# Four normalized graph layers with attention and Laplacian terms over batches

A Trainium2 kernel in raw Bass, and a series of changes to it. Each change is traced through the code, then its result is given.

The kernel carries eight batches through four graph layers that share one adjacency matrix. `iterations` unrolls trips -1 to 2 and 7 to 9 around a `Fori` for trips 3 to 6, and the flags `nxt`, `cur`, `prev` and `last` let one trip work on four successive batches at different layers. PE multiplies fp16 high and low parts in three products and accumulates in PSUM: `r0` and `r1` hold two banks each, `av` three and `m7` one. Scalar makes the high parts (Vector makes those of the weights and of `sj`) and the Tanh and Exp steps, Vector makes the low parts and the statistics, Pool takes the inverse roots, and Sync moves the batches. Dependencies between engines are carried by named semaphores, most with a count per batch, and `Count.link` chains dependent Vector instructions through such a semaphore.

## The inputs

The reference program's inputs, by name, type and shape:

~~~text
x: float32 [8, 1024, 128]
adj: float32 [1024, 1024]
L0_gnn_weight: float32 [128, 128]
L0_gnn_bias: float32 [128]
L1_gnn_q: float32 [128, 128]
L1_gnn_k: float32 [128, 128]
L1_gnn_v: float32 [128, 128]
L2_gnn_g_w: float32 [257]
L2_gnn_g_b: float32 []
L2_gnn_weight: float32 [128, 128]
L2_gnn_bias: float32 [128]
L3_gnn_weight: float32 [3, 1, 128, 128]
L3_gnn_bias: float32 [1, 1, 128]
~~~

## The kernel

This version passes the check below. Parts that the changes do not touch are left out, as marked.

~~~python
import concourse.bass as bass
from concourse import mybir
from contextlib import ExitStack
import numpy as np
F32 = mybir.dt.float32
F16 = mybir.dt.float16
U32 = mybir.dt.uint32
ALU = mybir.AluOpType
ACT = mybir.ActivationFunctionType
AX = mybir.AxisListType
B, N, D = 8, 1024, 128
P = 128
C = N // P
HALF = 512
EPS = 1e-5
NORM_FLOOR = 1e-12
MIN_MAX = 1e-30
POW2_MASK = 0x7F800000
X_UP = 16.0
SUM_UP = 4096.0
SJ_UP = 1024.0
W_DOWN = 1.0 / 32
Q_DOWN = 1.0 / 4
ADJ_UP = 256.0
LAP_UP = 64.0
LO_UP = 2048.0
P_UP = 16.0
Y0_DOWN = 1.0 / 1024
Y2_DOWN = 1.0 / 1024
TANH_CAP = 8.0
ROOT, ARG, SHIFT = 5, 6, 7
LN_ARG = 5
LN_LINKS = 6
V_CHUNKS = 4
AVW = 130
RING = 4
AHEAD = 3
LAP_CHUNKS = ((0, 2), (2, 8))
class Count:
    def __init__(self, eng, sem, b, per):
        self.eng, self.sem, self.base, self.per, self.n = eng, sem, b * per, per, 0
    def mark(self, ins):
        ins.then_inc(self.sem, 1)
        self.n += 1
    def wait(self):
        self.eng.wait_ge(self.sem, self.base + self.n)
    def link(self, ins):
        self.mark(ins)
        self.wait()
    def end(self):
        assert self.n == self.per, (self.n, self.per)
def adj_resnorm(nc, x, adj, w0, b0, q, k, v, gw, gb, w2, b2, w3, b3, out):
    ctx = ExitStack()
    with ctx:
        def sb(name, shape, dt=F32):
            return ctx.enter_context(nc.sbuf_tensor(name, shape, dt))
        def ps(name, shape):
            return ctx.enter_context(nc.psum_tensor(name, shape, F32))
        def sem(name):
            return ctx.enter_context(nc.semaphore(name))
# ... lines 61 to 102 left out
        xq = sb("xq", [P, 2, N], F16)
        pq = sb("pq", [P, C, D])
        u = sb("u", [P, C, D])
        outb = sb("outb", [P, C, D])
        stats = sb("stats", [P, 5, C, 2, 3])
        pair = sb("pair", [P, C, 2])
        minus_half = sb("minus_half", [P, C])
        small = sb("small", [P, 5, 8, C])
        rsum, rinv = sb("rsum", [P, 9]), sb("rinv", [P, C])
        junk = att[:].rearrange("p r n -> p (r n)").bitcast(F16)
        dis_bc = pq[:].rearrange("p c d -> p (c d)")
        lap_f = u[:].rearrange("p c d -> p (c d)")
        lap_g = outb[:].rearrange("p c d -> p (c d)")
        r0 = ps("r0", [P, N])
        r1 = ps("r1", [P, N])
        av = ps("av", [P, 3, HALF])
        m7 = ps("m7", [P, HALF])
        r2 = av[:].rearrange("p a n -> p (a n)")[:, 0:N]
        def cd(ap):
            return ap.rearrange("p (c d) -> p c d", c=C)
# ... lines 123 to 130 left out
        S = {n_: sem(n_) for n_ in names}
        adj_in = [sem(f"adj_in{c}") for c in range(C)]
        block = ctx.enter_context(nc.Block())
        def half(h):
            return slice(h * HALF, (h + 1) * HALF)
        def chunk(c):
            return slice(c * P, (c + 1) * P)
        def half_chunks(h):
            return slice(h * C // 2, (h + 1) * C // 2)
        def is_first(i, n):
            return isinstance(i, int) and i == n
        def iterations(eng, body):
            body(-1, True, False, False, False)
            body(0, True, True, False, False)
            body(1, True, True, True, False)
            body(2, True, True, True, True)
            with eng.Fori(3, B - 1) as i:
                body(i, True, True, True, True)
            body(B - 1, False, True, True, True)
            body(B, False, False, True, True)
            body(B + 1, False, False, False, True)
        x_v = x.rearrange("b (c p) d -> b p c d", p=P)
        @block.sync
        def _(sp):
            sp.dma_start(x0[:], x_v[0]).then_inc(S["x_in"], 16)
            adj_v = adj.rearrange("(c p) m -> c p m", p=P)
            for c in range(C):
                sp.dma_start(adj_rows[:, c, :], adj_v[c]).then_inc(adj_in[c], 16)
            out_v = out.rearrange("b (c p) d -> b p c d", p=P)
            def body(i, nxt, cur, prev, last):
                if nxt and cur:
                    sp.wait_ge(S["e0"], i + 1)
                    sp.dma_start(x0[:], x_v[i + 1]).then_inc(S["x_in"], 16)
                if last:
                    sp.wait_ge(S["ln3_a"], i - 1)
                    sp.dma_start(out_v[i - 2], outb[:]).then_inc(S["stored"], 16)
# ... lines 167 to 169 left out
        def _(pool):
# ... lines 171 to 176 left out
            def inverse_root(dst, src):
                return nc.gpsimd.tensor_tensor(dst, src, minus_half[:], ALU.pow)
            def norm_root(k_, b):
                pool.wait_ge(S[f"ln{k_}"], LN_LINKS * b + LN_ARG)
                inverse_root(small[:, k_, ROOT], small[:, k_, ARG]).then_inc(S[f"ln{k_}_r"], 1)
            def body(i, nxt, cur, prev, last):
# ... lines 183 to 188 left out
                if is_first(i, -1):
                    pool.wait_ge(S["deg_ok"], C)
                    inverse_root(dis[:], deg[:]).then_inc(S["dis_ok"], 1)
                if nxt:
                    pool.wait_ge(S["e0_c"], 7 * (i + 2))
# ... lines 194 to 197 left out
        def _(act):
# ... lines 199 to 203 left out
            for dst, src in ((b0_bc[:], b0), (b2_bc[:], b2), (b3_bc[:], b3.rearrange("a b d -> (a b d)")),
                             (wj_bc[:], gw[0:D]), (wi_bc[:], gw[D:2 * D]), (wr_gb[:, 0:1], gw[2 * D:2 * D + 1]),
                             (wr_gb[:, 1:2], gb)):
                act.dma_start(dst, src.partition_broadcast(P)).then_inc(S["w_in"], 16)
            def copy(dst, src, scale=1.0, **more):
                return nc.scalar.activation(dst, src, ACT.Copy, scale=scale, **more)
            for c in range(C):
                act.wait_ge(S["tr"], c + 1)
                src = cd((r0, r1)[c % 2][:])
                copy(a_hi[:, :, chunk(c)], src, ADJ_UP).then_inc(S["adj_hi"], 1)
                copy(adjT[:, :, chunk(c)], src, LO_UP * P_UP).then_inc(S["adj_cp"], 1)
            def lap_hi_part(first, last_):
                for c in range(first, last_):
                    act.wait_ge(S["lap_st"], 2 * (c + 1))
                    copy(lap[:, 0, c, :], (lap_f, lap_g)[c % 2]).then_inc(S["lap_hi"], 1)
            def norm(k_, b, t, first):
                act.wait_ge(S[f"ln{k_}"], LN_LINKS * (b + 1))
                for j in range(first, C):
                    l_ = nc.scalar.activation(t[:, j], t[:, j], ACT.Identity, scale=small[:, k_, ROOT, j:j + 1],
                                              bias=small[:, k_, SHIFT, j:j + 1])
                l_.then_inc(S[f"ln{k_}_a"], 1)
            def body(i, nxt, cur, prev, last):
                t8 = i * C
                def y2_half(h):
                    act.wait_ge(S["y2_mm"], 2 * (i - 1) + h + 1)
                    if h == 0:
                        act.wait_ge(S["p0_mm"], 2 * (i + 1 if cur or nxt else B))
                    copy(yT[:, 0, half(h)], m7[:], Y2_DOWN).then_inc(S["y2_hi"], 1)
                def x0_hi():
                    act.wait_ge(S["x_st"], 5 * (i + 2))
                    if cur:
                        act.wait_ge(S["y0_mm"], 2 * (i + 1))
                    copy(x0s[:, 0], x0[:], xinv[:]).then_inc(S["x_hi"], 1)
                def p_hi_part(t):
                    act.wait_ge(S["pm"], t8 + t + 1)
                    if not (is_first(i, 0) and t < RING):
                        act.wait_ge(S["av_mm"], t8 + t - RING + 1)
                    s = t % RING
                    copy(p_hi[:, s], att[:, s], 1.0 / LO_UP).then_inc(S["ph"], 1)
                if cur:
                    for t in range(C):
                        s = t % RING
                        act.wait_ge(S["s_mm"], t8 + t + 1)
                        if not (is_first(i, 0) and t < RING):
                            act.wait_ge(S["pl"], t8 + t - RING + 1)
                        nc.scalar.activation(att[:, s], (r1, r0)[t % 2][:], ACT.Tanh, scale=c_tanh).then_inc(S["th"], 1)
                        act.wait_ge(S["th"], t8 + t + 1)
                        nc.scalar.activation(att[:, s], att[:, s], ACT.Exp, scale=TANH_CAP).then_inc(S["ex"], 1)
                        if t >= 1:
                            p_hi_part(t - 1)
                        if t == 4 and last:
                            norm(3, i - 2, outb, 0)
                        if t == 6 and prev:
                            y2_half(0)
                        if t == 5 and nxt:
                            x0_hi()
                    p_hi_part(C - 1)
                else:
                    if last:
                        norm(3, i - 2, outb, 0)
                    if prev:
                        y2_half(0)
                    if nxt:
                        x0_hi()
                if is_first(i, -1):
                    for c in range(C):
                        copy(junk[:, c * N:(c + 1) * N], adj_rows[:, c, :], accum_out=deg[:, c:c + 1]).then_inc(S["deg_ok"], 1)
                if prev:
                    y2_half(1)
                    norm(2, i - 1, x3, V_CHUNKS)
                if i in (-1, 0) if isinstance(i, int) else False:
                    lap_hi_part(*LAP_CHUNKS[i + 1])
                if nxt:
                    for h in range(2):
                        act.wait_ge(S["y0_mm"], 2 * (i + 1) + h + 1)
                        if prev and h == 0:
                            act.wait_ge(S["p2_mm"], i)
                        copy(yT[:, 0, half(h)], r1[:, half(h)], Y0_DOWN).then_inc(S["y0_hi"], 1)
                if prev:
                    for h in range(2):
                        act.wait_ge(S["x3t_mm"], 2 * (i - 1) + h + 1)
                        if last and h == 0:
                            act.wait_ge(S["o_mm"], i - 1)
                        copy(xq[:, 0, half(h)], r0[:, half(h)], X_UP).then_inc(S["x3t_hi"], 1)
                    for h in range(2):
                        act.wait_ge(S["r_mm"], 2 * (i - 1) + h + 1)
                        copy(gr[:, 0, half(h)], r2[:, half(h)], W_DOWN).then_inc(S["r_hi"], 1)
                    act.wait_ge(S["p_mm"], i)
                    if last:
                        act.wait_ge(S["q_lo"], 2 * (i - 1))
                    copy(pq[:], cd(r0[:]), W_DOWN * Q_DOWN).then_inc(S["p_cp"], 1)
                if cur:
                    norm(1, i, x2, 0)
                if nxt:
                    norm(0, i + 1, x1, V_CHUNKS)
                def q_hi(h):
                    act.wait_ge(S["q_ok"], 2 * (i - 1) + h + 1)
                    if h == 0:
                        act.wait_ge(S["u_mm"], i)
                    copy(cd(xq[:, 0])[:, half_chunks(h)], pq[:, half_chunks(h)]).then_inc(S["q_hi"], 1)
                if prev:
                    q_hi(0)
                if nxt:
                    for h in range(2):
                        act.wait_ge(S["x1t_mm"], 2 * (i + 1) + h + 1)
                        copy(x1T[:, 0, half(h)], r1[:, half(h)], X_UP).then_inc(S["x1t_hi"], 1)
                if prev:
                    q_hi(1)
                if nxt:
                    for h in range(2):
                        act.wait_ge(S["g_mm"], 2 * (i + 1) + h + 1)
                        if prev and h == 0:
                            act.wait_ge(S["t_mm"], 2 * i)
                        copy(gr[:, 0, half(h)], r2[:, half(h)], W_DOWN).then_inc(S["g_hi"], 1)
                    for h in range(2):
                        act.wait_ge(S["v_mm"], 2 * (i + 1) + h + 1)
                        if cur and h == 0:
                            act.wait_ge(S["av_mm"], C * (i + 1))
                        copy(vhi[:, half_chunks(h), 0:D], cd(r1[:])[:, half_chunks(h)], W_DOWN).then_inc(S["v_hi"], 1)
                    act.wait_ge(S["v_hi"], 2 * (i + 2))
                    copy(vhs[:, :, 0:D], vhi[:, :, 0:D], 1.0 / LO_UP).then_inc(S["v_s"], 1)
                if cur:
                    act.wait_ge(S["ln1_a"], i + 1)
                    if prev:
                        act.wait_ge(S["y2_mm"], 2 * i)
                    copy(x2s[:, 0], x2[:], X_UP).then_inc(S["x2_hi"], 1)
            iterations(act, body)
        @block.vector
        def _(dve):
# ... lines 333 to 335 left out
            def row(ap, n=C):
                return ap.unsqueeze(1).to_broadcast([P, n, D])
            def chunk_stats(k_, src):
                for j in range(C):
                    l_ = nc.vector.bn_stats(stats[:, k_, j].rearrange("p a k -> p (a k)"), src[:, j])
                return l_
            def ln_begin(k_, b, src):
                ch = Count(dve, S[f"ln{k_}"], b, LN_ARG)
                ch.base = LN_LINKS * b
                st, sm = stats[:, k_], small[:, k_]
                ch.link(chunk_stats(k_, src))
                me, mo = st[:, :, 0, 1], st[:, :, 1, 1]
                tt(sm[:, 0], me, mo, ALU.add)
                tt(sm[:, 1], me, mo, ALU.subtract)
                ch.link(tt(sm[:, 2], st[:, :, 0, 2], st[:, :, 1, 2], ALU.add))
                tt(sm[:, 3], sm[:, 1], sm[:, 1], ALU.mult)
                ch.link(ts(sm[:, 4], sm[:, 0], -0.5, None, ALU.mult))
                ch.link(stt(sm[:, 0], sm[:, 3], D / 4.0, sm[:, 2], ALU.mult, ALU.add))
                ch.mark(ts(sm[:, ARG], sm[:, 0], 1.0 / D, EPS, ALU.mult, ALU.add))
                ch.end()
            def ln_shift(k_, b):
                dve.wait_ge(S[f"ln{k_}_r"], b + 1)
                sm = small[:, k_]
                tt(sm[:, SHIFT], sm[:, 4], sm[:, ROOT], ALU.mult).then_inc(S[f"ln{k_}"], 1)
            def ln_norm(k_, b, t):
                dve.wait_ge(S[f"ln{k_}"], LN_LINKS * (b + 1))
                sm = small[:, k_]
                for j in range(V_CHUNKS):
                    l_ = ts(t[:, j], t[:, j], sm[:, ROOT, j:j + 1], sm[:, SHIFT, j:j + 1], ALU.mult, ALU.add)
                l_.then_inc(S[f"ln{k_}_v"], 1)
            nc.vector.memset(ones[:], 1.0)
            nc.vector.memset(one_sj[:, :, 0:1], 1.0)
            nc.vector.memset(vhi[:, :, D:D + 1], 1.0)
            nc.vector.memset(vhs[:, :, D:D + 1], 1.0 / LO_UP).then_inc(S["const_ok"], 1)
            def x0_max(b):
                dve.wait_ge(S["x_in"], 16 * (b + 1))
                nc.vector.tensor_reduce(xmax[:], x0[:].rearrange("p c d -> p (c d)"), AX.X, ALU.max,
                                        apply_absolute_value=True).then_inc(S["x_max"], 1)
            def x0_scales(b):
                ch = Count(dve, S["x_st"], b, 5)
                dve.wait_ge(S["x_sum"], b + 1)
                ch.link(ts(xpow[:], m7[:, 4:5], MIN_MAX, None, ALU.max))
                ch.link(ts(xpow[:].bitcast(U32), xpow[:].bitcast(U32), POW2_MASK, None, ALU.bitwise_and))
                ch.link(nc.vector.reciprocal(xinv[:], xpow[:]))
                ch.mark(ts(c_y0[:], xpow[:], 1.0 / SUM_UP, None, ALU.mult))
                ch.mark(ts(xinv[:], xinv[:], SUM_UP, None, ALU.mult))
                ch.end()
            def x0_lo(b):
                dve.wait_ge(S["x_hi"], b + 1)
                stt(x0s[:, 1], x0[:], xinv[:], x0s[:, 0], ALU.mult, ALU.subtract).then_inc(S["x_lo"], 1)
            x0_max(0)
            dve.wait_ge(S["qk_t"], 1)
            nc.vector.tensor_copy(qT, m7[:, 0:P])
            nc.vector.tensor_copy(kT, m7[:, P:2 * P]).then_inc(S["qk_c"], 1)
            dve.wait_ge(S["m_mm"], 1)
            nc.vector.tensor_copy(m_sb, m7[:, 2 * P:3 * P]).then_inc(S["m_cp"], 1)
            x0_scales(0)
            for c in range(C):
                dve.wait_ge(S["adj_cp"], c + 1)
                stt(a_lo[:, :, chunk(c)], adjT[:, :, chunk(c)], ADJ_UP / (LO_UP * P_UP), a_hi[:, :, chunk(c)],
                    ALU.mult, ALU.subtract).then_inc(S["adj_lo"], 1)
                if c == 0:
                    dve.wait_ge(S["ident_ok"], 3)
                    ts(ident_up[:], ident[:], ADJ_UP, None, ALU.mult).then_inc(S["adj_lo"], 1)
            def weights():
                dve.wait_ge(S["w_in"], 16 * 11)
                tt(w3c[:, 2], w3_sb[:, 0], w3_sb[:, 2], ALU.subtract)
                nc.vector.tensor_copy(w3c[:, 0], w3_sb[:, 2])
                nc.vector.tensor_copy(w3c[:, 1], w3_sb[:, 1]).then_inc(S["m_cp"], 1)
                dve.wait_ge(S["m_cp"], 2)
                for j, w in enumerate((w0_sb, m_sb, v_sb, w2_sb[:], w3c.rearrange("p k d -> p (k d)"))):
                    nc.vector.tensor_reduce(wmax[:, j:j + 1], w, AX.X, ALU.max,
                                            apply_absolute_value=True).then_inc(S["w_max"], 1)
                ch = Count(dve, S["wj_c"], 0, 6)
                ch.link(nc.vector.tensor_reduce(wjp[:, 0:1], wj_bc[:], AX.X, ALU.add, apply_absolute_value=True))
                ch.link(ts(wjp[:, 1:2], wjp[:, 0:1], MIN_MAX, None, ALU.max))
                ch.link(ts(wjp[:, 1:2].bitcast(U32), wjp[:, 1:2].bitcast(U32), POW2_MASK, None, ALU.bitwise_and))
                ts(wjp[:, 3:4], wjp[:, 1:2], 1.0 / (X_UP * SJ_UP), None, ALU.mult)
                ch.link(nc.vector.reciprocal(wjp[:, 2:3], wjp[:, 1:2]))
                ch.link(ts(wjp[:, 2:3], wjp[:, 2:3], SJ_UP, None, ALU.mult))
                ch.link(ts(wj_bc[:], wj_bc[:], wjp[:, 2:3], None, ALU.mult))
                ch.end()
                dve.wait_ge(S["w_sum"], 1)
                ch = Count(dve, S["w_red"], 0, 12)
                ch.link(ts(wpow[:], m7[:, 3 * P:3 * P + 5], MIN_MAX, None, ALU.max))
                ch.link(ts(wpow[:].bitcast(U32), wpow[:].bitcast(U32), POW2_MASK, None, ALU.bitwise_and))
                ch.link(nc.vector.reciprocal(winv[:], wpow[:]))
                ch.link(ts(winv[:], winv[:], SUM_UP, None, ALU.mult))
                parts = ((w0_sb, w0s[:, 0], w0s[:, 1]), (m_sb, ms[:, 0], ms[:, 1]),
                         (v_sb, vs[:, 0], vs[:, 1]), (w2_sb[:], w2s[:, 0], w2s[:, 1]),
                         (w3c, w3s[:, :, 0], w3s[:, :, 1]))
                for j, (w, hi, lo) in enumerate(parts):
                    ch.link(ts(hi, w, winv[:, j:j + 1], None, ALU.mult))
                    l_ = stt(lo, w, winv[:, j:j + 1], hi, ALU.mult, ALU.subtract)
                ch.mark(l_)
                xw = X_UP * SUM_UP
                ts(c_w0, wpow[:, 0:1], 1.0 / (ADJ_UP * Y0_DOWN * SUM_UP), None, ALU.mult)
                ts(c_tanh, wpow[:, 1:2], 1.0 / (X_UP * xw * W_DOWN * float(np.sqrt(float(D))) * TANH_CAP), None, ALU.mult)
                ts(c_v, wpow[:, 2:3], 1.0 / (xw * W_DOWN), None, ALU.mult)
                ts(c_u, wpow[:, 4:5], 1.0 / xw, None, ALU.mult)
                ts(c_o, wpow[:, 4:5], 1.0 / (xw * W_DOWN * Q_DOWN * LAP_UP), None, ALU.mult)
                ch.link(ts(c_l2, wpow[:, 3:4], 1.0 / (xw * ADJ_UP * Y2_DOWN), None, ALU.mult))
                ch.link(ts(c_l2, c_l2, wr_gb[:, 0:1], None, ALU.mult))
                ch.end()
            def laplacian(first, last_):
                def row_of(c):
                    f = (lap_f, lap_g)[c % 2]
                    if c >= 2:
                        dve.wait_ge(S["lap_lo"], c - 1)
                    stt(f, adjT[:, c, :], dis[:, c:c + 1], dis_bc, ALU.mult, ALU.mult).then_inc(S["lap_st"], 1)
                    dve.wait_ge(S["lap_st"], 2 * c + 1)
                    stt(f[:, chunk(c)], ident[:], LAP_UP, f[:, chunk(c)], ALU.mult, ALU.add).then_inc(S["lap_st"], 1)
                if first == 0:
                    dve.wait_ge(S["dis_ok"], 1)
                    for c in range(C):
                        l_ = ts(tmp[:, c], ident[:], dis[:, c:c + 1], None, ALU.mult)
                    l_.then_inc(S["diag_ok"], 1)
                    dve.wait_ge(S["dbc_mm"], 1)
                    ts(dis_bc, r0[:], -LAP_UP / (LO_UP * P_UP), None, ALU.mult).then_inc(S["diag_ok"], 1)
                    dve.wait_ge(S["diag_ok"], 2)
                row_of(first)
                for c in range(first, last_):
                    if c + 1 < last_:
                        row_of(c + 1)
                    dve.wait_ge(S["lap_hi"], c + 1)
                    tt(lap[:, 1, c, :], (lap_f, lap_g)[c % 2], lap[:, 0, c, :], ALU.subtract).then_inc(S["lap_lo"], 1)
            def body(i, nxt, cur, prev, last):
                t8 = i * C
                def split_lo(dst, src, scale, hi, name, count):
                    dve.wait_ge(S[name + "_hi"], count)
                    stt(dst, src, scale, hi, ALU.mult, ALU.subtract).then_inc(S[name + "_lo"], 1)
                def mask(t):
                    dve.wait_ge(S["ex"], t8 + t + 1)
                    s = t % RING
                    tt(att[:, s], att[:, s], adjT[:, t, :], ALU.mult).then_inc(S["pm"], 1)
                def p_lo_part(t):
                    dve.wait_ge(S["ph"], t8 + t + 1)
                    s = t % RING
                    stt(p_lo[:, s], p_hi[:, s], -LO_UP, att[:, s], ALU.mult, ALU.add).then_inc(S["pl"], 1)
                def y2_half(h):
                    split_lo(yT[:, 1, half(h)], m7[:], Y2_DOWN, yT[:, 0, half(h)], "y2", 2 * (i - 1) + h + 1)
                def sums():
                    ch = Count(dve, S["xb_c"], i - 1, 2)
                    dve.wait_ge(S["xx_mm"], i)
                    ch.link(nc.vector.tensor_copy(xs[:, 0:3], m7[:, 0:3]))
                    ts(xb[:, 0], xs[:, 0:1].to_broadcast([P, P]), 1.0 / X_UP, None, ALU.mult)
                    ch.link(tt(xs[:, 3:4], xs[:, 1:2], xs[:, 2:3], ALU.add))
                    ch.end()
                    ts(xb[:, 1], xs[:, 3:4].to_broadcast([P, P]), wjp[:, 3:4], None, ALU.mult).then_inc(S["xb_ok"], 1)
                def relu_residual():
                    dve.wait_ge(S["fa"], i - 1)
                    if not is_first(i, 2):
                        dve.wait_ge(S["stored"], 16 * (i - 2))
                    stt(outb[:], u[:], 0.0, x3[:], ALU.max, ALU.add).then_inc(S["f_c"], 1)
                def finish_norm():
                    dve.wait_ge(S["f_c"], i - 1)
                    ln_begin(3, i - 2, outb)
# ... lines 493 to 518 left out
                else:
                    if last:
                        relu_residual()
                        finish_norm()
                        ln_shift(3, i - 2)
                    if prev:
                        y2_half(0)
                    if nxt:
                        x0_lo(i + 1)
                if is_first(i, -1):
                    weights()
                if prev:
                    y2_half(1)
                    ch = Count(dve, S["l2_c"], i - 1, 3)
                    dve.wait_ge(S["rr_mm"], i)
                    tt(r2b[:], m7[:, P:2 * P], b2_bc[:], ALU.add)
                    for j in range(C):
                        l_ = stt(x3[:, j], m7[:, 0:P], sig[:, j:j + 1], x2[:, j], ALU.mult, ALU.add)
                    ch.link(l_)
                    ch.link(tt(x3[:], x3[:], row(r2b[:]), ALU.add))
                    dve.wait_ge(S["p2_mm"], i)
                    ch.link(stt(x3[:], cd(r0[:]), c_l2, x3[:], ALU.mult, ALU.add))
                    ch.end()
                    ln_begin(2, i - 1, x3)
                if cur:
                    ch = Count(dve, S["e1a_c"], i, 2)
                    dve.wait_ge(S["av_mm"], C * (i + 1))
                    for k_ in range(3):
                        w = min(3, C - 3 * k_)
                        l_ = nc.vector.reciprocal(rsum[:, 3 * k_:3 * k_ + w], av[:, k_, D:D + AVW * (w - 1) + 1:AVW])
                    ch.link(l_)
                    ch.link(ts(rinv[:], rsum[:, 0:C], c_v, None, ALU.mult))
                    ch.end()
                    for j in range(C):
                        o = (j % 3) * AVW
                        l_ = stt(x2[:, j], av[:, j // 3, o:o + D], rinv[:, j:j + 1], x1[:, j], ALU.mult, ALU.add)
                    l_.then_inc(S["e1a"], 1)
                if prev:
                    ln_shift(2, i - 1)
                    ln_norm(2, i - 1, x3)
                if cur:
                    dve.wait_ge(S["e1a"], i + 1)
                    ln_begin(1, i, x2)
                if isinstance(i, int) and i in (-1, 0):
                    laplacian(*LAP_CHUNKS[i + 1])
                if nxt:
                    for h in range(2):
                        split_lo(yT[:, 1, half(h)], r1[:, half(h)], Y0_DOWN, yT[:, 0, half(h)], "y0", 2 * (i + 1) + h + 1)
                if cur:
                    ln_shift(1, i)
                if prev:
                    for h in range(2):
                        split_lo(xq[:, 1, half(h)], r0[:, half(h)], X_UP, xq[:, 0, half(h)], "x3t", 2 * (i - 1) + h + 1)
                    for h in range(2):
                        split_lo(gr[:, 1, half(h)], r2[:, half(h)], W_DOWN, gr[:, 0, half(h)], "r", 2 * (i - 1) + h + 1)
                def u_part():
                    dve.wait_ge(S["u_mm"], i)
                    stt(u[:], cd(r2), c_u, row(b3_bc[:]), ALU.mult, ALU.add).then_inc(S["u_ok"], 1)
                def q_part(h):
                    hc = half_chunks(h)
                    dve.wait_ge(S["t_mm"], 2 * (i - 1) + h + 1)
                    dve.wait_ge(S["p_cp"], i)
                    stt(pq[:, hc], cd(r0[:])[:, hc], 2.0 * Q_DOWN / LAP_UP, pq[:, hc], ALU.mult, ALU.add).then_inc(S["q_ok"], 1)
                def q_lo(h):
                    hc = half_chunks(h)
                    dve.wait_ge(S["q_hi"], 2 * (i - 1) + h + 1)
                    tt(cd(xq[:, 1])[:, hc], pq[:, hc], cd(xq[:, 0])[:, hc], ALU.subtract).then_inc(S["q_lo"], 1)
                if nxt:
                    ch = Count(dve, S["e0_c"], i + 1, 7)
                    dve.wait_ge(S["p0_mm"], 2 * (i + 2))
                    ch.link(ts(small[:, 4, 2, 0:1], c_y0[:], c_w0, None, ALU.mult))
                    ch.link(stt(x1[:], cd(r1[:]), small[:, 4, 2, 0:1], row(b0_bc[:]), ALU.mult, ALU.add))
                    ch.link(chunk_stats(4, x1))
                    ch.link(tt(pair[:], stats[:, 4, :, :, 1], stats[:, 4, :, :, 1], ALU.mult))
                    ch.link(stt(pair[:], pair[:], D / 2.0, stats[:, 4, :, :, 2], ALU.mult, ALU.add))
                    ch.link(tt(small[:, 4, 0], pair[:, :, 0], pair[:, :, 1], ALU.add))
                    ch.mark(ts(small[:, 4, ARG], small[:, 4, 0], NORM_FLOOR * NORM_FLOOR, None, ALU.max))
                    ch.end()
                if prev:
                    u_part()
                if nxt:
                    dve.wait_ge(S["norm_r"], i + 2)
# ... lines 601 to 624 left out
                if cur:
# ... lines 626 to 635 left out
                    dve.wait_ge(S["x2_hi"], i + 1)
                    stt(x2s[:, 1], x2[:], X_UP, x2s[:, 0], ALU.mult, ALU.subtract).then_inc(S["e1b"], 1)
            iterations(dve, body)
        @block.tensor
        def _(pe):
# ... lines 641 to 643 left out
            nc.tensor.transpose(m7[:, 0:P], q_sb, ident[:])
            nc.tensor.transpose(m7[:, P:2 * P], k_sb, ident[:]).then_inc(S["qk_t"], 1)
            pe.wait_ge(S["qk_c"], 1)
            pe.wait_ge(S["x_max"], 1)
            pe.wait_ge(S["const_ok"], 1)
            mm(m7[:, 4:5], ones[:], xmax[:], start=True, stop=True).then_inc(S["x_sum"], 1)
            mm(m7[:, 2 * P:3 * P], qT, kT, start=True, stop=True).then_inc(S["m_mm"], 1)
            for c in range(C):
                pe.wait_ge(adj_in[c], 16)
# ... lines 653 to 658 left out
            def split_product(dst, s_hi, s_lo, m_hi, m_lo, start, stop):
                mm(dst, s_hi, m_hi, start=start, stop=False, skip_group_check=True)
                mm(dst, s_hi, m_lo, start=False, stop=False, skip_group_check=True)
                return mm(dst, s_lo, m_hi, start=False, stop=stop, skip_group_check=True)
            def transpose_half(dst, src, h):
                for j in range(h * C // 2, (h + 1) * C // 2):
                    l_ = nc.tensor.transpose(dst[:, chunk(j)], src[:, j], ident[:])
                return l_
            def project_half(dst, srcT, w_hi, w_lo, h):
                for j in range(h * C // 2, (h + 1) * C // 2):
                    l_ = split_product(dst[:, chunk(j)], srcT[:, 0, chunk(j)], srcT[:, 1, chunk(j)], w_hi, w_lo, True, True)
                return l_
            def project(dst, srcT, w_hi, w_lo):
                project_half(dst, srcT, w_hi, w_lo, 0)
                return project_half(dst, srcT, w_hi, w_lo, 1)
            def apply_laplacian(dst, src, first, last_):
                for j in range(first, last_):
                    for m in range(C):
                        l_ = split_product(dst[:, chunk(j)], lap[:, 0, m, chunk(j)], lap[:, 1, m, chunk(j)],
                                           src[:, 0, chunk(m)], src[:, 1, chunk(m)], m == 0, m == C - 1)
                return l_
            def body(i, nxt, cur, prev, last):
                t8 = i * C
                def scores(t):
                    if t == 0:
                        pe.wait_ge(S["v_lo"], 2 * (i + 1))
                    elif t == 1:
                        if last:
                            pe.wait_ge(S["fa"], i - 1)
                    else:
                        pe.wait_ge(S["th"], t8 + t - 1)
                    dst = (r1, r0)[t % 2]
                    for h in range(2):
                        l_ = split_product(dst[:, half(h)], x1T[:, 0, chunk(t)], x1T[:, 1, chunk(t)],
                                           gr[:, 0, half(h)], gr[:, 1, half(h)], True, True)
                    l_.then_inc(S["s_mm"], 1)
                def attend(t):
                    pe.wait_ge(S["pl"], t8 + t + 1)
                    if t == 0 and not is_first(i, 0):
                        pe.wait_ge(S["e1a"], i)
                    s = t % RING
                    for j in range(C):
                        o = (j % 3) * AVW
                        acc = av[:, j // 3, o:o + D + 1]
                        mm(acc, p_hi[:, s, chunk(j)], vhi[:, t, 0:D + 1], start=(t == 0 and j % 3 == 0), stop=False,
                           skip_group_check=True)
                        mm(acc[:, 0:D], p_hi[:, s, chunk(j)], vlo[:, t, :], start=False, stop=False, skip_group_check=True)
                        l_ = mm(acc, p_lo[:, s, chunk(j)], vhs[:, t, 0:D + 1], start=False, stop=(t == C - 1),
                                skip_group_check=True)
                    l_.then_inc(S["av_mm"], 1)
                def adj_x2(part):
                    h, m0 = part // 4, 2 * (part % 4)
                    if part == 0:
                        pe.wait_ge(S["xb_ok"], i)
                        if nxt and cur:
                            pe.wait_ge(S["x_st"], 5 * (i + 1) + 1)
                    if part == 4:
                        pe.wait_ge(S["y2_lo"], 2 * i - 1)
                    for m in range(m0, m0 + 2):
                        l_ = split_product(m7[:], x2s[:, 0, m], x2s[:, 1, m], a_hi[:, m, half(h)], a_lo[:, m, half(h)],
                                           m == 0, m == C - 1)
                    if part % 4 == 3:
                        l_.then_inc(S["y2_mm"], 1)
                def sums():
                    pe.wait_ge(S["e1b"], i)
                    if last:
                        pe.wait_ge(S["ln2_v"], i - 1)
                    for j in range(C):
                        mm(m7[:, 0:3], x2s[:, 0, j], one_sj[:, j], start=(j == 0), stop=False, skip_group_check=True)
                        l_ = mm(m7[:, 0:2], x2s[:, 1, j], one_sj[:, j, 0:2], start=False, stop=(j == C - 1),
                                skip_group_check=True)
                    l_.then_inc(S["xx_mm"], 1)
                def adj_x0_half(h):
                    own = [m for m in range(C) if m // (C // 2) == h]
                    order = own + [m for m in range(C) if m not in own]
                    for n_, m in enumerate(order):
                        l_ = split_product(r1[:, half(h)], x0s[:, 0, m], x0s[:, 1, m], a_hi[:, m, half(h)],
                                           a_lo[:, m, half(h)], n_ == 0, n_ == C - 1)
                        if m in own:
                            for part in range(2):
                                mm(r1[:, chunk(m)], x0s[:, part, m], ident_up[:], start=False, stop=False,
                                   skip_group_check=True)
                    l_.then_inc(S["y0_mm"], 1)
                if cur:
                    scores(0)
                    scores(1)
                if nxt and cur:
                    if last:
                        pe.wait_ge(S["ln2_v"], i - 1)
                    pe.wait_ge(S["x_max"], i + 2)
                    mm(m7[:, 4:5], ones[:], xmax[:], start=True, stop=True).then_inc(S["x_sum"], 1)
                if prev:
                    sums()
                if cur:
                    scores(2)
                if prev:
                    adj_x2(0)
                for t in range(AHEAD, C):
                    if cur:
                        scores(t)
                        attend(t - AHEAD)
                    if prev and t < C - 1:
                        adj_x2(t - AHEAD + 1)
                if prev:
                    adj_x2(C - AHEAD - 1)
                for t in range(C - AHEAD, C):
                    if cur:
                        attend(t)
                    if prev and t < C - 1:
                        adj_x2(t)
                    if prev and t == C - 2:
                        adj_x2(t + 1)
                if prev:
                    pe.wait_ge(S["y2_lo"], 2 * i)
                    mm(m7[:, 0:P], xb[:, 0], w2_sb[:], start=True, stop=True)
                    mm(m7[:, P:2 * P], xb[:, 1], w2_sb[:], start=True, stop=True).then_inc(S["rr_mm"], 1)
                    if cur:
                        pe.wait_ge(S["th"], t8 + C)
                    elif last:
                        pe.wait_ge(S["fa"], i - 1)
                    project(r0, yT, w2s[:, 0], w2s[:, 1]).then_inc(S["p2_mm"], 1)
                if nxt:
                    if is_first(i, -1):
                        pe.wait_ge(S["m_cp"], 1)
                        pe.wait_ge(S["x_st"], 1)
                        pe.wait_ge(S["w_max"], 5)
                        mm(m7[:, 3 * P:3 * P + 5], ones[:], wmax[:], start=True, stop=True).then_inc(S["w_sum"], 1)
                        pe.wait_ge(S["adj_lo"], C + 1)
                    if cur:
# ... lines 788 to 797 left out
                if prev:
                    pe.wait_ge(S["ln2_v"], i)
                    transpose_half(r0, x3, 0).then_inc(S["x3t_mm"], 1)
                    pe.wait_ge(S["ln2_a"], i)
                    transpose_half(r0, x3, 1).then_inc(S["x3t_mm"], 1)
                if nxt:
                    if is_first(i, -1):
                        pe.wait_ge(S["w_red"], 12)
                    for h in range(2):
                        pe.wait_ge(S["y0_lo"], 2 * (i + 1) + h + 1)
                        project_half(r1, yT, w0s[:, 0], w0s[:, 1], h).then_inc(S["p0_mm"], 1)
                if prev:
                    if cur:
                        pe.wait_ge(S["e1a"], i + 1)
                    for h in range(2):
                        pe.wait_ge(S["x3t_lo"], 2 * (i - 1) + h + 1)
                        project_half(r2, xq, w3s[:, 0, 0], w3s[:, 0, 1], h).then_inc(S["r_mm"], 1)
                    project(r0, xq, w3s[:, 1, 0], w3s[:, 1, 1]).then_inc(S["p_mm"], 1)
                    pe.wait_ge(S["r_lo"], 2 * i - 1)
                    project_half(r2, xq, w3s[:, 2, 0], w3s[:, 2, 1], 0)
                    pe.wait_ge(S["r_lo"], 2 * i)
                    project_half(r2, xq, w3s[:, 2, 0], w3s[:, 2, 1], 1).then_inc(S["u_mm"], 1)
                    pe.wait_ge(S["p_cp"], i)
                    if is_first(i, 1):
                        pe.wait_ge(S["lap_lo"], C)
                    apply_laplacian(r0, gr, 0, C // 2).then_inc(S["t_mm"], 1)
                    apply_laplacian(r0, gr, C // 2, C - 1)
                if nxt:
                    pe.wait_ge(S["ln0_v"], i + 2)
                    transpose_half(r1, x1, 0).then_inc(S["x1t_mm"], 1)
                    pe.wait_ge(S["ln0_a"], i + 2)
                    transpose_half(r1, x1, 1).then_inc(S["x1t_mm"], 1)
                if prev:
                    apply_laplacian(r0, gr, C - 1, C).then_inc(S["t_mm"], 1)
                if nxt:
                    if prev:
# ... lines 834 to 844 left out
_INS = ["x", "adj", "L0_gnn_weight", "L0_gnn_bias", "L1_gnn_q", "L1_gnn_k", "L1_gnn_v", "L2_gnn_g_w", "L2_gnn_g_b",
        "L2_gnn_weight", "L2_gnn_bias", "L3_gnn_weight", "L3_gnn_bias"]
def kernel(**inputs):
# ... lines 848 to 853 left out
    for name in _INS:
# ... lines 855 to 858 left out
        args.append(nc.dram_tensor(f"in_{name}", a.shape, _mybir.dt.from_np(a.dtype), kind="ExternalInput").ap())
    args.append(nc.dram_tensor("out_0", (B, N, D), _mybir.dt.float32, kind="ExternalOutput").ap())
# ... lines 861 to 864 left out
~~~

## The check

Each version is built for the chip and then run in the instruction-level simulator with its race detector on. The run must end, and the outputs must be finite and agree with the reference within bounds. A version can fail by a data race (a PSUM bank conflict among them), a semaphore race, a deadlock, NaN or inf, wrong values, a read of memory that it has not written, or a refusal by the build. The simulator fills memory that was never written with NaN and refuses most reads of bytes that still belong to an earlier tile.

## Change 1, to the kernel above

~~~diff
--- before.py
+++ after.py
@@ -440,8 +440,6 @@
             def laplacian(first, last_):
                 def row_of(c):
                     f = (lap_f, lap_g)[c % 2]
-                    if c >= 2:
-                        dve.wait_ge(S["lap_lo"], c - 1)
                     stt(f, adjT[:, c, :], dis[:, c:c + 1], dis_bc, ALU.mult, ALU.mult).then_inc(S["lap_st"], 1)
                     dve.wait_ge(S["lap_st"], 2 * c + 1)
                     stt(f[:, chunk(c)], ident[:], LAP_UP, f[:, chunk(c)], ALU.mult, ALU.add).then_inc(S["lap_st"], 1)
@@ -525,6 +523,8 @@
                         y2_half(0)
                     if nxt:
                         x0_lo(i + 1)
+                def y0_half(h):
+                    split_lo(yT[:, 1, half(h)], r1[:, half(h)], Y0_DOWN, yT[:, 0, half(h)], "y0", 2 * (i + 1) + h + 1)
                 if is_first(i, -1):
                     weights()
                 if prev:
@@ -549,6 +549,8 @@
                     ch.link(l_)
                     ch.link(ts(rinv[:], rsum[:, 0:C], c_v, None, ALU.mult))
                     ch.end()
+                    if prev and nxt:
+                        y0_half(0)
                     for j in range(C):
                         o = (j % 3) * AVW
                         l_ = stt(x2[:, j], av[:, j // 3, o:o + D], rinv[:, j:j + 1], x1[:, j], ALU.mult, ALU.add)
@@ -556,21 +558,20 @@
                 if prev:
                     ln_shift(2, i - 1)
                     ln_norm(2, i - 1, x3)
-                if cur:
+                if isinstance(i, int) and i in (-1, 0):
+                    laplacian(*LAP_CHUNKS[i + 1])
+                if nxt and not (prev and cur):
+                    y0_half(0)
+                if nxt:
+                    y0_half(1)
+                if prev:
+                    for h in range(2):
+                        split_lo(xq[:, 1, half(h)], r0[:, half(h)], X_UP, xq[:, 0, half(h)], "x3t", 2 * (i - 1) + h + 1)
+                def r_half(h):
+                    split_lo(gr[:, 1, half(h)], r2[:, half(h)], W_DOWN, gr[:, 0, half(h)], "r", 2 * (i - 1) + h + 1)
+                def ln1_begin():
                     dve.wait_ge(S["e1a"], i + 1)
                     ln_begin(1, i, x2)
-                if isinstance(i, int) and i in (-1, 0):
-                    laplacian(*LAP_CHUNKS[i + 1])
-                if nxt:
-                    for h in range(2):
-                        split_lo(yT[:, 1, half(h)], r1[:, half(h)], Y0_DOWN, yT[:, 0, half(h)], "y0", 2 * (i + 1) + h + 1)
-                if cur:
-                    ln_shift(1, i)
-                if prev:
-                    for h in range(2):
-                        split_lo(xq[:, 1, half(h)], r0[:, half(h)], X_UP, xq[:, 0, half(h)], "x3t", 2 * (i - 1) + h + 1)
-                    for h in range(2):
-                        split_lo(gr[:, 1, half(h)], r2[:, half(h)], W_DOWN, gr[:, 0, half(h)], "r", 2 * (i - 1) + h + 1)
                 def u_part():
                     dve.wait_ge(S["u_mm"], i)
                     stt(u[:], cd(r2), c_u, row(b3_bc[:]), ALU.mult, ALU.add).then_inc(S["u_ok"], 1)
@@ -588,6 +589,9 @@
                     dve.wait_ge(S["p0_mm"], 2 * (i + 2))
                     ch.link(ts(small[:, 4, 2, 0:1], c_y0[:], c_w0, None, ALU.mult))
                     ch.link(stt(x1[:], cd(r1[:]), small[:, 4, 2, 0:1], row(b0_bc[:]), ALU.mult, ALU.add))
+                    if prev:
+                        r_half(0)
+                        r_half(1)
                     ch.link(chunk_stats(4, x1))
                     ch.link(tt(pair[:], stats[:, 4, :, :, 1], stats[:, 4, :, :, 1], ALU.mult))
                     ch.link(stt(pair[:], pair[:], D / 2.0, stats[:, 4, :, :, 2], ALU.mult, ALU.add))
@@ -709,7 +713,7 @@
                 def adj_x2(part):
                     h, m0 = part // 4, 2 * (part % 4)
                     if part == 0:
-                        pe.wait_ge(S["xb_ok"], i)
+                        pe.wait_ge(S["xb_c"], 2 * i - 1)
                         if nxt and cur:
                             pe.wait_ge(S["x_st"], 5 * (i + 1) + 1)
                     if part == 4:
@@ -756,8 +760,11 @@
                 for t in range(AHEAD, C):
                     if cur:
                         scores(t)
+                    if prev and t == AHEAD:
+                        adj_x2(1)
+                    if cur:
                         attend(t - AHEAD)
-                    if prev and t < C - 1:
+                    if prev and AHEAD < t < C - 2:
                         adj_x2(t - AHEAD + 1)
                 if prev:
                     adj_x2(C - AHEAD - 1)
@@ -770,6 +777,7 @@
                         adj_x2(t + 1)
                 if prev:
                     pe.wait_ge(S["y2_lo"], 2 * i)
+                    pe.wait_ge(S["xb_ok"], i)
                     mm(m7[:, 0:P], xb[:, 0], w2_sb[:], start=True, stop=True)
                     mm(m7[:, P:2 * P], xb[:, 1], w2_sb[:], start=True, stop=True).then_inc(S["rr_mm"], 1)
                     if cur:
~~~

The change drops a `lap_lo` wait, moves `y0_half(0)` into the `e1a` block, wraps or moves the `ln1` and `r` steps, and reorders `adj_x2` and its waits. Two things are to be checked: whether `ln1` and `r_lo` receive every increment awaited in each iteration, and whether Scalar can signal `y0_hi` for `y0_half(0)` before Vector reaches `ln_shift(2, i - 1)`.

`r_half` is called only under `if nxt:` and `if prev:`, so trips 1 to 6 raise `r_lo` to 12, while PE awaits 13 in trip 7. The diff also removes the inline `ln_begin(1, i, x2)` and `ln_shift(1, i)` and defines `ln1_begin` without adding a call, although Scalar's `norm(1, i, x2, 0)` awaits `ln1` at 6 in trip 0. The first place fails.

In trip 1 Vector awaits `y0_hi` at 5 ahead of `ln_shift(2, i - 1)`. Scalar queues `norm(2, i - 1, x3, V_CHUNKS)` before that copy, awaiting `ln2` at 6, whose sixth increment is that shift: a circle.

Trip 0's `laplacian(2, 8)` comes earlier, since Scalar queues `lap_hi_part` before `norm(1, i, x2, 0)`. After `lap_hi` reaches 3, Vector issues row 2's subtract, which reads `lap_f`, a view of `u`. The next instruction, the first `stt` of `row_of(4)`, overwrites `lap_f`. Vector's latest wait on itself, `lap_st` at 7, reaches only as far as row 3's first `stt`; `lap_hi` covers Scalar's read. No wait orders the subtract's read before this write.

Verdict: it fails with a data race.

Result: the version failed with a data race.

~~~text
RaceCondition: Single-core race (core 0)
WRITE(u) without proper synchronization with prior op READ(u) which is DVE instruction #164, but this WRITE is only synchronized with DVE instructions through #162.
Prior Instruction I-1271 : DVE TensorTensor wait:S[lap_hi]>=3 out=[dt.float16@lap_set+10240:[[16384, 128], [1, 1024]]] in=[dt.float32@u_set:[[1024, 128], [1, 1024]], dt.float16@lap_set+2048:[[16384, 128], [1, 1024]]] op=AluOpType.subtract  update:S[lap_lo]++1
[cut]
~~~

## Change 2, to the kernel above

~~~diff
--- before.py
+++ after.py
@@ -709,7 +709,7 @@
                 def adj_x2(part):
                     h, m0 = part // 4, 2 * (part % 4)
                     if part == 0:
-                        pe.wait_ge(S["xb_ok"], i)
+                        pe.wait_ge(S["xb_c"], 2 * i - 1)
                         if nxt and cur:
                             pe.wait_ge(S["x_st"], 5 * (i + 1) + 1)
                     if part == 4:
@@ -756,8 +756,11 @@
                 for t in range(AHEAD, C):
                     if cur:
                         scores(t)
+                    if prev and t == AHEAD:
+                        adj_x2(1)
+                    if cur:
                         attend(t - AHEAD)
-                    if prev and t < C - 1:
+                    if prev and AHEAD < t < C - 2:
                         adj_x2(t - AHEAD + 1)
                 if prev:
                     adj_x2(C - AHEAD - 1)
@@ -770,6 +773,7 @@
                         adj_x2(t + 1)
                 if prev:
                     pe.wait_ge(S["y2_lo"], 2 * i)
+                    pe.wait_ge(S["xb_ok"], i)
                     mm(m7[:, 0:P], xb[:, 0], w2_sb[:], start=True, stop=True)
                     mm(m7[:, P:2 * P], xb[:, 1], w2_sb[:], start=True, stop=True).then_inc(S["rr_mm"], 1)
                     if cur:
~~~

The change makes `adj_x2(0)` wait on `xb_c` instead of `xb_ok`, moves the `xb_ok` wait to the `xb` products, and alters where parts 1 and 4 are issued. Two things are to be checked: whether `xb_c` at `2 * i - 1` implies that Vector has finished reading the sums in `m7`, and whether the issued `adj_x2` parts accumulate every chunk of both halves exactly once.

`sums()` builds `Count(dve, S["xb_c"], i - 1, 2)`, whose base is 2(i - 1), so the increment to `2 * i - 1` is attached to `nc.vector.tensor_copy(xs[:, 0:3], m7[:, 0:3])`, that function's only read of `m7`. The Trainium skill's PSUM page says such an increment fires on completion, so the read is over before part 0 overwrites the bank. The three Vector instructions after it touch `xs`, `xb` and `wjp`, wait only on `xb_c` at 2i - 1 and 2i, and end in `xb_ok`, which PE now awaits before it reads `xb[:, 0]`.

Part p covers two chunks, from 2(p % 4), of half p // 4. Part 0 precedes the loop; t = 3, 4 and 5 issue parts 1, 2 and 3; t = 6 and 7 issue none. Part 4 follows, then t = 5 issues part 5 and t = 6 issues parts 6 and 7. Part 1 has no wait of its own, and `attend(0)` behind it writes the banks of `av`, so its start flag clears no bits in `m7`. Each half sums all eight chunks once.

Verdict: it passes the check.

Result: the version passed the check.

## Change 3, to the kernel above

~~~diff
--- before.py
+++ after.py
@@ -109,7 +109,7 @@
         minus_half = sb("minus_half", [P, C])
         small = sb("small", [P, 5, 8, C])
         rsum, rinv = sb("rsum", [P, 9]), sb("rinv", [P, C])
-        junk = att[:].rearrange("p r n -> p (r n)").bitcast(F16)
+        junk = att[:, 0]
         dis_bc = pq[:].rearrange("p c d -> p (c d)")
         lap_f = u[:].rearrange("p c d -> p (c d)")
         lap_g = outb[:].rearrange("p c d -> p (c d)")
@@ -267,7 +267,7 @@
                         x0_hi()
                 if is_first(i, -1):
                     for c in range(C):
-                        copy(junk[:, c * N:(c + 1) * N], adj_rows[:, c, :], accum_out=deg[:, c:c + 1]).then_inc(S["deg_ok"], 1)
+                        copy(junk, adj_rows[:, c, :], accum_out=deg[:, c:c + 1]).then_inc(S["deg_ok"], 1)
                 if prev:
                     y2_half(1)
                     norm(2, i - 1, x3, V_CHUNKS)
@@ -440,8 +440,6 @@
             def laplacian(first, last_):
                 def row_of(c):
                     f = (lap_f, lap_g)[c % 2]
-                    if c >= 2:
-                        dve.wait_ge(S["lap_lo"], c - 1)
                     stt(f, adjT[:, c, :], dis[:, c:c + 1], dis_bc, ALU.mult, ALU.mult).then_inc(S["lap_st"], 1)
                     dve.wait_ge(S["lap_st"], 2 * c + 1)
                     stt(f[:, chunk(c)], ident[:], LAP_UP, f[:, chunk(c)], ALU.mult, ALU.add).then_inc(S["lap_st"], 1)
~~~

The change makes all eight degree copies write their discarded output to `att[:, 0]` in the tile's own dtype, and drops the `lap_lo` wait in `row_of`. Two things are to be checked: whether the successive Scalar writes to `att[:, 0]` are ordered among themselves without a wait, and whether all reads of `lap_f` or `lap_g` for row `c - 2` are ordered before `row_of(c)` overwrites it.

`att` has four rows of 1024 fp32 values; the replaced `junk` viewed them as 8192 fp16 values, one slice of 1024 per `c`. Now all eight copies write `att[:, 0]`. Each raises `deg_ok`, but the wait on it is Pool's `pool.wait_ge(S["deg_ok"], C)`; the Scalar loop holds no wait between copies. The Trainium skill's ScalarE page has back-to-back ACTIVATEs overlapping by about 93 ns, so issue order does not complete c = 0 before c = 1 starts, and no wait here orders their writes to the same bytes. These two writes are unordered. No result depends on their order: the sums go to separate columns `deg[:, c:c + 1]`, and Tanh rewrites `att[:, 0]` before Exp reads it.

In trip 0, row 2's subtract reads `lap_f`, and `row_of(4)` overwrites it directly afterwards. Vector has awaited `lap_st` at 7, which is row 3's first `stt`, and `lap_hi` at 3, which is Scalar's copy; neither covers the subtract. This second race lies later, because `laplacian` awaits `dis_ok`, which Pool raises only after all eight degree copies. The collision on `att` comes first.

Verdict: it fails with a data race.

Result: the version failed with a data race.

~~~text
RaceCondition: Single-core race (core 0)
WRITE(att) without proper synchronization with prior op WRITE(att) which is Activation instruction #31, but this WRITE is only synchronized with Activation instructions through #25.
Prior Instruction I-236 : ACT Activation out=[dt.float32@att_set:[[4096, 128], [1, 1024]], dt.float32@deg_set:[[8, 128], [1, 1]]] in=[dt.float32@lap_set:[[8192, 128], [1, 1024]], 0, 1, 0] func=ActivationFunctionType.Copy  update:S[deg_ok]++1
Current Instruction I-237 : ACT Activation out=[dt.float32@att_set:[[4096, 128], [1, 1024]], dt.float32@deg_set+1:[[8, 128], [1, 1]]] in=[dt.float32@lap_set+1024:[[8192, 128], [1, 1024]], 0, 1, 0] func=ActivationFunctionType.Copy  update:S[deg_ok]++1
~~~
